# Graph-attention kernel: the range threshold that selects the softmax path, and the row-tile loop of the general path on the vector engine

A Trainium2 kernel in raw Bass, reviewed for correctness before it was run.

## The reference

~~~python
import numpy as np
import jax
import jax.numpy as jnp
def _softmax(x, axis=-1):
    return jax.nn.softmax(x, axis=axis)
def _gelu(x):
    return jax.nn.gelu(x, approximate=True)
def _silu(x):
    return jax.nn.silu(x)
def _sigmoid(x):
    return jax.nn.sigmoid(x)
def _layernorm(x, axis=-1, eps=1e-05):
    m = jnp.mean(x, axis=axis, keepdims=True)
    v = jnp.var(x, axis=axis, keepdims=True)
    return (x - m) / jnp.sqrt(v + eps)
def _scatter_add(tgt, idx, src, axis=0):
    return tgt.at[idx].add(src)
def _segment_sum(src, seg, n):
    return jax.ops.segment_sum(src, seg, n)
kernel_name = 'mk_adj_preln_d1_adj_r2_e39c36'
def setup_inputs(seed: int=0):
    np.random.seed(seed)
    _w = jnp.asarray
    def _rec_inputs():
        import jax
        import jax.numpy as jnp
        _gk = jax.random.key(seed)
        x = -0.0005207 + 1.001 * jax.random.normal(jax.random.fold_in(_gk, 1), (4096, 128), jnp.float32)
        _w = (1.0 + jnp.arange(4096, dtype=jnp.float32)) ** (-0.5)
        _w = _w / _w.mean()
        _pij = jnp.clip(0.00390625 * _w[:, None] * _w[None, :], 0.0, 1.0)
        _a = jax.random.uniform(jax.random.fold_in(_gk, 2), (4096, 4096)) < _pij
        adj = _a.astype(jnp.int32)
        return (x, adj)
    x, adj = _rec_inputs()
    def _L0_gnn_setup():
        import jax, jax.numpy as jnp
        import numpy as np
        ALPHA = 0.2
        NEG_INF = -9000000000000000.0
        key = jax.random.key(seed)
        k1, k2, k3, k4 = jax.random.split(key, 4)
        N, F_in, F_out = (4096, 128, 128)
        x = jax.random.normal(k1, (N, F_in), dtype=jnp.float32)
        adj = jax.random.randint(k2, (N, N), 0, 2, dtype=jnp.int32)
        W = jax.random.normal(k3, (F_in, F_out), dtype=jnp.float32) * (1.0 / np.sqrt(F_in))
        a = jax.random.normal(k4, (2 * F_out, 1), dtype=jnp.float32) * 0.05
        return {'x': x, 'adj': adj, 'W': W, 'a': a}
    _L0_gnn_all = _L0_gnn_setup()
    _L0_gnn_in = {k: v for k, v in _L0_gnn_all.items() if k in ('W', 'a')}
    del _L0_gnn_all
    return {'x': x, 'adj': adj, 'L0_gnn_W': _L0_gnn_in['W'], 'L0_gnn_a': _L0_gnn_in['a']}
def reference(x, adj, L0_gnn_W, L0_gnn_a):
    import jax
    import jax.numpy as jnp
    def _L0_gnn_ref(x, adj, W, a):
        import jax, jax.numpy as jnp
        import numpy as np
        ALPHA = 0.2
        NEG_INF = -9000000000000000.0
        h = x @ W
        F_out = h.shape[1]
        a1 = a[:F_out, 0]
        a2 = a[F_out:, 0]
        s1 = h @ a1
        s2 = h @ a2
        e = jax.nn.leaky_relu(s1[:, None] + s2[None, :], negative_slope=ALPHA)
        scores = jnp.where(adj > 0, e, NEG_INF)
        attention = jax.nn.softmax(scores, axis=1)
        h_prime = attention @ h
        return jax.nn.elu(h_prime)
    h = jnp.maximum(_layernorm(x, axis=-1), 0.0)
    x = x + _L0_gnn_ref(h, adj, L0_gnn_W, L0_gnn_a)
    return x
_drawn_inputs = setup_inputs
def setup_inputs(seed=0):
    import zlib
    import numpy as np
    out = dict(_drawn_inputs(seed))
    spreads = {}
    factors = {}
    for name, (base, spread) in spreads.items():
        noise = np.random.default_rng([zlib.crc32(name.encode()), seed]).standard_normal(out[name].shape)
        drawn = base * np.exp(spread * noise) if base else spread * noise
        out[name] = jnp.asarray(drawn.astype(out[name].dtype))
    for name, factor in factors.items():
        out[name] = (out[name] * factor).astype(out[name].dtype)
    return out
~~~

## The kernel before

This version passed the check below.

~~~python
import concourse.bass as bass
from concourse import mybir
from contextlib import ExitStack
def gat_kernel(nc: bass.Bass, x: bass.AP, adj: bass.AP, adjT: bass.AP, W: bass.AP, wT: bass.AP, a: bass.AP,
               out: bass.AP):
    import math
    fp32 = mybir.dt.float32
    fp16 = mybir.dt.float16
    bf16 = mybir.dt.bfloat16
    i32 = mybir.dt.int32
    ALU = mybir.AluOpType
    ACT = mybir.ActivationFunctionType
    AX = mybir.AxisListType
    P = 128
    N, F = x.shape
    T = N // P
    GT = 4
    G = T // GT
    GC = GT * P
    ST = 8
    S = T // ST
    SC = ST * P
    U = T // GT
    UC = GT * SC
    R = 4
    D = F + 1
    EPS = 1e-5
    SLOPE = 0.2
    NEG = -9000000000000000.0
    LIFT = 2.0 ** 96
    LOGTOP = 12 * math.log(2.0)
    GSCALE = 1024.0
    WINDOW = 6.0
    NORM2_MAX, NORM2_MIN = 30.0, 2.0 ** -8
    TRUNC = 1.0 - 2.0 ** -11
    x_v = x.rearrange("(p t) f -> p t f", p=P)
    out_v = out.rearrange("(p t) f -> p t f", p=P)
    adj_v = adj.rearrange("(p t) n -> t p n", p=P)
    ctx = ExitStack()
    with ctx:
        def sb(name, shape, dt=fp32):
            return ctx.enter_context(nc.sbuf_tensor(name, shape, dt))
        def sem(name):
            return ctx.enter_context(nc.semaphore(name))
        xs = sb("xs", [P, T, F])
        ww = sb("ww", [P, F + 2])
        wT_sb = sb("wT_sb", [P, F])
        a_sb = sb("a_sb", [P, 2])
        wa_bc = sb("wa_bc", [P, P])
        ident = sb("ident", [P, P])
        ones = sb("ones", [P, P])
        bst = sb("bst", [P, T, 6])
        mv = sb("mv", [P, T, 2])
        std = sb("std", [P, T])
        rstd = sb("rstd", [P, T])
        ysum = sb("ysum", [P, G + 1])
        ysum_bc = sb("ysum_bc", [P, P])
        hsum = sb("hsum", [P, F])
        hs = sb("hs", [P, T, D])
        sc = sb("sc", [P, T, 2])
        st = sb("st", [P, 4])
        m5 = sb("m5", [P, 1])
        diag = sb("diag", [4, 4])
        mx = sb("mx", [P, 4])
        bias_cq = sb("bias_cq", [P, 1])
        neg_m2 = sb("neg_m2", [P, 1])
        viol = sb("viol", [P, 4])
        flag = sb("flag", [P, 1], i32)
        sq = sb("sq", [P, F])
        cp = sb("cp", [P, N])
        qf = sb("qf", [P, T])
        qp = sb("qp", [P, T])
        vf = sb("vf", [P, T])
        gf = sb("gf", [P, 2, GT, D])
        gs = sb("gs", [P, T, 2 * D], fp16)
        ring = sb("ring", [P, R, UC], i32)
        mask = sb("mask", [P, 2, UC], bf16)
        w = sb("w", [P, 2, GT, SC])
        xn = w[:, 0, 0, :].rearrange("p (g k f) -> p g k f", g=2, k=GT)
        yT = w[:, 0, 1, :].rearrange("p (g n) -> p g n", g=2)
        zt = sb("zt", [P, ST])
        rt = sb("rt", [P, ST])
        late = sb("late", [P, ST * (2 * D + 2 * F)])
        s1_bc = late[:, 0:N]
        acc = late[:, 0:ST * 2 * D].rearrange("p (k c) -> p k c", k=ST)
        res = late[:, ST * 2 * D:ST * (2 * D + F)].rearrange("p (k c) -> p k c", k=ST)
        en = late[:, ST * (2 * D + F):ST * (2 * D + 2 * F)].rearrange("p (k c) -> p k c", k=ST)
        row_adj = ring[:, 0, :]
        scores = w[:, 0, :, :].rearrange("p b n -> p (b n)")
        penalty = w[:, 1, :, :].rearrange("p b n -> p (b n)")
        scores_t = scores.rearrange("p (q t) -> p t q", t=T)
        s2_bc = cp[:, :]
        s2_bc_t = cp[:, :].rearrange("p (q t) -> p t q", t=T)
        probs_T = late[:, 0:GC]
        g_hp = late[:, GC:GC + F]
        g_en = late[:, GC + F:GC + 2 * F]
        g_res = late[:, GC + 2 * F:GC + 3 * F]
        g_cols = late[:, GC + 3 * F:GC + 3 * F + 4]
        neg_max, den = g_cols[:, 0:1], g_cols[:, 1:2]
        ps = ctx.enter_context(nc.psum_tensor("ps", [P, 8, 512], fp32))
        cp16 = cp[:, :].bitcast(fp16).rearrange("p (n h) -> p n h", h=2)
        qp16 = qp[:, :].bitcast(fp16).rearrange("p (n h) -> p n h", h=2)
        w16 = [[w[:, k, b, :].bitcast(fp16).rearrange("p (n h) -> p n h", h=2) for b in range(GT)] for k in range(2)]
        x_in = [sem(f"x_in{c}") for c in range(4)]
        w_in = sem("w_in")
        adj_in = [sem(f"adj_in{k}") for k in range(R)]
        out_done = sem("out_done")
        ident_zero = sem("ident_zero")
        ident_ready = sem("ident_ready")
        wa_mm = sem("wa_mm")
        ww_ready = sem("ww_ready")
        norm_ready = sem("norm_ready")
        dve_step = sem("dve_step")
        act_step = sem("act_step")
        pool_step = sem("pool_step")
        var_ready = sem("var_ready")
        std_ready = sem("std_ready")
        xn_ready = sem("xn_ready")
        xT_ready = sem("xT_ready")
        yT_ready = sem("yT_ready")
        h_mm = sem("h_mm")
        s1_mm = sem("s1_mm")
        h_ready = sem("h_ready")
        s1_ready = sem("s1_ready")
        ysum_ready = sem("ysum_ready")
        hsum_mm = sem("hsum_mm")
        hsum_ready = sem("hsum_ready")
        st_ready = sem("st_ready")
        st_t = sem("st_t")
        diag_ready = sem("diag_ready")
        mx_mm = sem("mx_mm")
        bias_ready = sem("bias_ready")
        flag_ready = sem("flag_ready")
        v_ready = sem("v_ready")
        qc_hi = sem("qc_hi")
        qc_ready = sem("qc_ready")
        gf_ready = sem("gf_ready")
        g_hi = sem("g_hi")
        g_ready = sem("g_ready")
        mask_ready = sem("mask_ready")
        w_ready = sem("w_ready")
        w_used = sem("w_used")
        acc_done = sem("acc_done")
        evac_a = sem("evac_a")
        evac_d = sem("evac_d")
        t_ready = sem("t_ready")
        r_ready = sem("r_ready")
        hp_ready = sem("hp_ready")
        hz_ready = sem("hz_ready")
        en_ready = sem("en_ready")
        res_ready = sem("res_ready")
        gen_col = sem("gen_col")
        gen_row = sem("gen_row")
        gen_s2 = sem("gen_s2")
        gen_adj = sem("gen_adj")
        gen_step = sem("gen_step")
        gen_scores = sem("gen_scores")
        gen_probs = sem("gen_probs")
        gen_turned = sem("gen_turned")
        gen_copied = sem("gen_copied")
        gen_num = sem("gen_num")
        gen_min = sem("gen_min")
        gen_exp = sem("gen_exp")
        gen_res = sem("gen_res")
        gen_out = sem("gen_out")
        block = ctx.enter_context(nc.Block())
        def chosen(eng):
            eng.wait_ge(flag_ready, 1)
            return eng.value_load(flag[0:1, 0:1], min_val=0, max_val=1)
        @block.sync
        def _(sp):
            for c in range(4):
                sp.dma_start(xs[:, c * 8:(c + 1) * 8, :], x_v[:, c * 8:(c + 1) * 8, :]).then_inc(x_in[c], 16)
            for k in range(R):
                sp.dma_start(ring[:, k, :], adjT[k // U, k % U]).then_inc(adj_in[k], 16)
            adj_units = adjT.rearrange("s u p n -> (s u) p n")
            general = chosen(sp)
            with sp.If(general == 0):
                with sp.Fori(1, S * U // R) as r:
                    for k in range(R):
                        sp.wait_ge(mask_ready, r * R + (k - R + 1))
                        sp.dma_start(ring[:, k, :], adj_units[r * R + k]).then_inc(adj_in[k], 16)
            with sp.If(general == 1):
                for k in range(R):
                    sp.wait_ge(adj_in[k], 16)
                sp.dma_start(row_adj, adj_v[0]).then_inc(gen_adj, 16)
                with sp.Fori(1, T) as t:
                    sp.wait_ge(gen_scores, t)
                    sp.dma_start(row_adj, adj_v[t]).then_inc(gen_adj, 16)
        @block.gpsimd
        def _(pool):
            nc.gpsimd.memset(ones[:, :], 1.0)
            nc.gpsimd.memset(hs[:, :, F:D], 1.0)
            nc.gpsimd.memset(ident[:, :], 0.0).then_inc(ident_zero, 1)
            pool.wait_ge(ident_zero, 1)
            nc.gpsimd.affine_select(out=ident[:, :], in_=ident[:, :], compare_op=ALU.not_equal, fill=1.0,
                                    base=0, pattern=[[-1, P]], channel_multiplier=1).then_inc(ident_ready, 1)
            general = chosen(pool)
            with pool.If(general == 0):
                pool.wait_ge(v_ready, 1)
                for u in range(U):
                    if u >= 2:
                        pool.wait_ge(g_ready, u - 1)
                    for k in range(GT):
                        t = u * GT + k
                        last = nc.gpsimd.tensor_scalar(gf[:, u % 2, k, :], hs[:, t, :], vf[:, t:t + 1], GSCALE,
                                                       ALU.mult, ALU.mult)
                    last.then_inc(gf_ready, 1)
                    pool.wait_ge(g_hi, u + 1)
                    nc.gpsimd.tensor_tensor(gs[:, u * GT:(u + 1) * GT, D:2 * D], gf[:, u % 2, :, :],
                                            gs[:, u * GT:(u + 1) * GT, 0:D], ALU.subtract).then_inc(g_ready, 1)
                with pool.Fori(0, S) as s:
                    pool.wait_ge(res_ready, s + 1)
                    pool.dma_start(out_v[:, bass.ds(s * ST, ST), :], res[:, :, :]).then_inc(out_done, 16)
                pool.wait_ge(out_done, 16 * S)
            with pool.If(general == 1):
                with pool.Fori(0, T) as t:
                    pool.wait_ge(gen_res, t + 1)
                    pool.dma_start(out_v[:, bass.ds(t, 1), :], g_res.unsqueeze(1)).then_inc(gen_out, 16)
                pool.wait_ge(gen_out, 16 * T)
        @block.tensor
        def _(pe):
            pe.wait_ge(w_in, 48)
            nc.tensor.matmul(ps[:, 7, 0:2], wT_sb[:, :], a_sb[:, :], start=True, stop=True).then_inc(wa_mm, 1)
            pe.wait_ge(ident_ready, 1)
            def transposes(g):
                pe.wait_ge(xn_ready, g + 1)
                if g >= 2:
                    pe.wait_ge(yT_ready, g - 1)
                for k in range(GT):
                    last = nc.tensor.transpose(ps[:, g % 2, k * P:(k + 1) * P], xn[:, g % 2, k, :], ident[:, :])
                last.then_inc(xT_ready, 1)
            transposes(0)
            pe.wait_ge(ww_ready, 1)
            for g in range(G):
                if g + 1 < G:
                    transposes(g + 1)
                pe.wait_ge(yT_ready, g + 1)
                if g >= 2:
                    pe.wait_ge(s1_ready, g - 1)
                nc.tensor.matmul(ps[:, 6 + g % 2, :], wa_bc[:, :], yT[:, g % 2, :], start=True,
                                 stop=True).then_inc(s1_mm, 1)
                if g >= 2:
                    pe.wait_ge(h_ready, g - 1)
                for k in range(GT):
                    last = nc.tensor.matmul(ps[:, 2 + 2 * (g % 2) + k // 2, (k % 2) * 256:(k % 2) * 256 + F + 2],
                                            yT[:, g % 2, k * P:(k + 1) * P], ww[:, :], start=True, stop=True)
                last.then_inc(h_mm, 1)
            pe.wait_ge(st_ready, 1)
            pe.wait_ge(norm_ready, 1)
            nc.tensor.transpose(ps[0:4, 0, 0:P], st[:, :], ident[:, :]).then_inc(st_t, 1)
            pe.wait_ge(diag_ready, 1)
            nc.tensor.matmul(ps[:, 1, 0:4], ones[0:4, :], diag[:, :], start=True, stop=True).then_inc(mx_mm, 1)
            pe.wait_ge(ysum_ready, 1)
            pe.wait_ge(s1_ready, G)
            nc.tensor.matmul(ps[:, 7, 0:F], ysum_bc[:, :], ww[:, 0:F], start=True, stop=True).then_inc(hsum_mm, 1)
            pe.wait_ge(hsum_ready, 1)
            pe.wait_ge(h_ready, G)
            pe.wait_ge(bias_ready, 1)
            def super_tile(s, first):
                for u in range(U):
                    if first:
                        pe.wait_ge(g_ready, u + 1)
                    for b in range(GT):
                        pe.wait_ge(w_ready, (s * U + u) * GT + b + 1)
                        jb = u * GT + b
                        for i in range(ST):
                            if jb == 0 and not first:
                                if i % 2 == 0:
                                    pe.wait_ge(evac_a, (s - 1) * 4 + i // 2 + 1)
                                else:
                                    pe.wait_ge(evac_d, (s - 1) * 4 + i // 2 + 1)
                            hi = w16[u % 2][b][:, i * P:(i + 1) * P, 1]
                            lo = w16[u % 2][b][:, i * P:(i + 1) * P, 0]
                            nc.tensor.matmul(ps[:, i, 0:2 * D], hi, gs[:, jb, :], start=(jb == 0), stop=False)
                            last = nc.tensor.matmul(ps[:, i, 0:D], lo, gs[:, jb, 0:D], start=False,
                                                    stop=(jb == T - 1))
                            if jb == T - 1:
                                last.then_inc(acc_done, 1)
                    if u < U - 1:
                        last.then_inc(w_used, 1)
            general = chosen(pe)
            with pe.If(general == 0):
                super_tile(0, True)
                with pe.Fori(1, S) as s:
                    super_tile(s, False)
            with pe.If(general == 1):
                with pe.Fori(0, T) as t:
                    pe.wait_ge(gen_col, t + 1)
                    nc.tensor.matmul(ps[:, 0, 0:P], sq[:, :], ident[:, :], start=True, stop=True).then_inc(gen_row, 1)
                with pe.Fori(0, T) as t:
                    pe.wait_ge(gen_probs, t + 1)
                    for g in range(G):
                        for k in range(GT):
                            last = nc.tensor.transpose(ps[:, 0, k * P:(k + 1) * P], scores_t[:, g * GT + k, :],
                                                       ident[:, :])
                        last.then_inc(gen_turned, 1)
                        pe.wait_ge(gen_copied, t * G + (g + 1))
                        for k in range(GT):
                            j = g * GT + k
                            last = nc.tensor.matmul(ps[:, 1, 0:F], probs_T[:, k * P:(k + 1) * P], hs[:, j, 0:F],
                                                    start=(j == 0), stop=(j == T - 1))
                    last.then_inc(gen_num, 1)
        @block.scalar
        def _(act):
            act.dma_start(wT_sb[:, :], wT).then_inc(w_in, 16)
            act.dma_start(ww[:, 0:F], W).then_inc(w_in, 16)
            act.dma_start(a_sb[:, :], a).then_inc(w_in, 16)
            act.wait_ge(w_in, 48)
            nc.scalar.activation(sq[:, :], wT_sb[:, :], ACT.Square, accum_out=st[:, 3:4]).then_inc(norm_ready, 1)
            def deviations(c):
                act.wait_ge(var_ready, c + 1)
                nc.scalar.activation(std[:, c * 8:(c + 1) * 8], mv[:, c * 8:(c + 1) * 8, 1], ACT.Sqrt,
                                     bias=EPS).then_inc(std_ready, 1)
            deviations(0)
            for c in range(4):
                if c < 3:
                    deviations(c + 1)
                for g in (2 * c, 2 * c + 1):
                    act.wait_ge(xT_ready, g + 1)
                    if g >= 2:
                        act.wait_ge(h_mm, g - 1)
                    nc.scalar.activation(yT[:, g % 2, :], ps[:, g % 2, :], ACT.Relu,
                                         accum_out=ysum[:, g:g + 1]).then_inc(yT_ready, 1)
                    act.wait_ge(s1_mm, g + 1)
                    nc.scalar.copy(s1_bc[:, g * GC:(g + 1) * GC], ps[:, 6 + g % 2, :]).then_inc(s1_ready, 1)
            act.wait_ge(bias_ready, 1)
            act.wait_ge(s1_ready, G)
            nc.scalar.activation(vf[:, :], sc[:, :, 1], ACT.Exp, bias=neg_m2[:, :]).then_inc(v_ready, 1)
            nc.scalar.activation(qf[:, :], sc[:, :, 1], ACT.Exp, bias=bias_cq[:, :],
                                 scale=SLOPE - 1.0).then_inc(act_step, 1)
            act.wait_ge(act_step, 1)
            nc.scalar.mul(qp16[:, :, 1], qf[:, :], TRUNC).then_inc(qc_hi, 1)
            for s in range(S):
                nc.scalar.activation(s1_bc[:, s * SC:(s + 1) * SC], s1_bc[:, s * SC:(s + 1) * SC], ACT.Exp,
                                     bias=bias_cq[:, :], scale=1.0 - SLOPE).then_inc(act_step, 1)
                act.wait_ge(act_step, s + 2)
                nc.scalar.mul(cp16[:, s * SC:(s + 1) * SC, 1], s1_bc[:, s * SC:(s + 1) * SC],
                              TRUNC).then_inc(qc_hi, 1)
            def g_high(u):
                act.wait_ge(gf_ready, u + 1)
                nc.scalar.copy(gs[:, u * GT:(u + 1) * GT, 0:D], gf[:, u % 2, :, :]).then_inc(g_hi, 1)
            def finish(s):
                for i in range(0, ST, 2):
                    act.wait_ge(acc_done, s * ST + i + 1)
                    nc.scalar.copy(acc[:, i, :], ps[:, i, 0:2 * D]).then_inc(evac_a, 1)
                act.wait_ge(r_ready, s + 1)
                for i in range(ST):
                    last = nc.scalar.mul(en[:, i, :], acc[:, i, 0:F], rt[:, i:i + 1])
                last.then_inc(hp_ready, 1)
                act.wait_ge(hz_ready, s + 1)
                nc.scalar.activation(en[:, :, :], en[:, :, :], ACT.Exp).then_inc(en_ready, 1)
            def units(s, first):
                for u in range(U):
                    if first:
                        g_high(u)
                    act.wait_ge(adj_in[u % R], 16 * (s * (U // R) + u // R + 1))
                    if not (first and u < 2):
                        act.wait_ge(w_ready, (s * U + u - 1) * GT)
                    nc.scalar.activation(mask[:, u % 2, :], ring[:, u % R, :], ACT.Relu,
                                         scale=LIFT).then_inc(mask_ready, 1)
                    if u == 1 and not first:
                        finish(s - 1)
            general = chosen(act)
            with act.If(general == 0):
                units(0, True)
                with act.Fori(1, S) as s:
                    units(s, False)
                finish(S - 1)
            with act.If(general == 1):
                with act.Fori(0, T) as t:
                    act.wait_ge(gen_scores, t + 1)
                    nc.scalar.activation(scores, scores, ACT.Exp, bias=neg_max, accum_out=den).then_inc(gen_probs, 1)
                    for g in range(G):
                        act.wait_ge(gen_turned, t * G + (g + 1))
                        nc.scalar.copy(probs_T, ps[:, 0, :]).then_inc(gen_copied, 1)
                    act.wait_ge(gen_min, t + 1)
                    nc.scalar.activation(g_en, g_en, ACT.Exp).then_inc(gen_exp, 1)
        @block.vector
        def _(dve):
            steps = [0]
            def step(ins):
                steps[0] += 1
                ins.then_inc(dve_step, 1)
                dve.wait_ge(dve_step, steps[0])
            dve.wait_ge(wa_mm, 1)
            step(nc.vector.tensor_copy(ww[:, F:F + 2], ps[:, 7, 0:2]))
            nc.vector.tensor_copy(wa_bc[:, :], ww[:, F:F + 1].to_broadcast([P, P])).then_inc(ww_ready, 1)
            def stats(c):
                dve.wait_ge(x_in[c], 16)
                for t in range(c * 8, c * 8 + 8):
                    last = nc.vector.bn_stats(bst[:, t, :], xs[:, t, :])
                step(last)
                for t in range(c * 8, c * 8 + 8):
                    last = nc.vector.bn_aggr(mv[:, t, :], bst[:, t, :])
                last.then_inc(var_ready, 1)
            def evac_h(g):
                dve.wait_ge(h_mm, g + 1)
                v = ps[:, 2 + 2 * (g % 2):4 + 2 * (g % 2), :].rearrange("p b (k c) -> p (b k) c", k=2)
                nc.vector.tensor_copy(hs[:, g * GT:(g + 1) * GT, 0:F], v[:, :, 0:F])
                nc.vector.tensor_copy(sc[:, g * GT:(g + 1) * GT, :], v[:, :, F:F + 2]).then_inc(h_ready, 1)
            stats(0)
            for c in range(4):
                if c < 3:
                    stats(c + 1)
                dve.wait_ge(std_ready, c + 1)
                step(nc.vector.reciprocal(rstd[:, c * 8:(c + 1) * 8], std[:, c * 8:(c + 1) * 8]))
                for g in (2 * c, 2 * c + 1):
                    if g >= 2:
                        dve.wait_ge(xT_ready, g - 1)
                    for k in range(GT):
                        t = g * GT + k
                        last = nc.vector.tensor_scalar(xn[:, g % 2, k, :], xs[:, t, :], mv[:, t, 0:1],
                                                       rstd[:, t:t + 1], ALU.subtract, ALU.mult)
                    last.then_inc(xn_ready, 1)
                    if g >= 1:
                        evac_h(g - 1)
            evac_h(G - 1)
            dve.wait_ge(h_ready, G)
            nc.vector.reduce_max(st[:, 0:2], sc[:, :, :].rearrange("p t c -> p c t"), AX.X)
            step(nc.vector.tensor_reduce(m5[:, :], sc[:, :, 1], AX.X, ALU.min))
            nc.vector.tensor_scalar(st[:, 2:3], m5[:, :], -1.0, None, ALU.mult).then_inc(st_ready, 1)
            dve.wait_ge(st_t, 1)
            step(nc.vector.reduce_max(m5[0:4, :], ps[0:4, 0, 0:P], AX.X))
            nc.vector.tensor_scalar(diag[:, :], ident[0:4, 0:4], m5[0:4, :], None, ALU.mult).then_inc(diag_ready, 1)
            dve.wait_ge(mx_mm, 1)
            step(nc.vector.tensor_copy(mx[:, :], ps[:, 1, 0:4]))
            step(nc.vector.tensor_tensor(viol[:, 0:1], mx[:, 0:1], mx[:, 2:3], ALU.max))
            nc.vector.tensor_scalar(bias_cq[:, :], viol[:, 0:1], SLOPE - 1.0, LOGTOP, ALU.mult, ALU.add)
            nc.vector.tensor_scalar(neg_m2[:, :], mx[:, 1:2], -1.0, None, ALU.mult).then_inc(bias_ready, 1)
            step(nc.vector.tensor_tensor(viol[:, 1:2], viol[:, 0:1], mx[:, 1:2], ALU.add))
            nc.vector.tensor_scalar(viol[:, 1:2], viol[:, 1:2], 1.0 - SLOPE, -WINDOW, ALU.mult, ALU.add)
            nc.vector.tensor_scalar(viol[:, 2:3], mx[:, 3:4], -NORM2_MAX, None, ALU.add)
            step(nc.vector.tensor_scalar(viol[:, 3:4], mx[:, 3:4], -1.0, NORM2_MIN, ALU.mult, ALU.add))
            step(nc.vector.reduce_max(m5[:, :], viol[:, 1:4], AX.X))
            nc.vector.tensor_scalar(flag[:, :], m5[:, :], 0.0, None, ALU.is_gt).then_inc(flag_ready, 1)
            dve.wait_ge(yT_ready, G)
            step(nc.vector.reduce_sum(ysum[:, G:G + 1], ysum[:, 0:G], AX.X))
            nc.vector.tensor_copy(ysum_bc[:, :], ysum[:, G:G + 1].to_broadcast([P, P])).then_inc(ysum_ready, 1)
            dve.wait_ge(qc_hi, 1)
            nc.vector.tensor_tensor(qp16[:, :, 0], qf[:, :], qp16[:, :, 1], ALU.subtract)
            dve.wait_ge(hsum_mm, 1)
            nc.vector.tensor_scalar(hsum[:, :], ps[:, 7, 0:F], 1.0 / N, None, ALU.mult).then_inc(hsum_ready, 1)
            for s in range(S):
                dve.wait_ge(qc_hi, s + 2)
                nc.vector.tensor_tensor(cp16[:, s * SC:(s + 1) * SC, 0], s1_bc[:, s * SC:(s + 1) * SC],
                                        cp16[:, s * SC:(s + 1) * SC, 1], ALU.subtract).then_inc(qc_ready, 1)
            dve.wait_ge(qc_ready, S)
            def evacuate(s):
                for i in range(1, ST, 2):
                    dve.wait_ge(acc_done, s * ST + i + 1)
                    nc.vector.tensor_copy(acc[:, i, :], ps[:, i, 0:2 * D]).then_inc(evac_d, 1)
            def finish(s):
                dve.wait_ge(evac_a, (s + 1) * 4)
                dve.wait_ge(evac_d, (s + 1) * 4)
                nc.vector.tensor_tensor(acc[:, :, 0:D], acc[:, :, 0:D], acc[:, :, D:2 * D],
                                        ALU.add).then_inc(t_ready, 1)
                dve.wait_ge(t_ready, 5 * s + 1)
                nc.vector.tensor_scalar(zt[:, :], acc[:, :, F], 0.0, None, ALU.is_equal).then_inc(t_ready, 1)
                dve.wait_ge(t_ready, 5 * s + 2)
                nc.vector.tensor_tensor(rt[:, :], acc[:, :, F], zt[:, :], ALU.add).then_inc(t_ready, 1)
                dve.wait_ge(t_ready, 5 * s + 3)
                nc.vector.reciprocal(rt[:, :], rt[:, :]).then_inc(r_ready, 1)
                dve.wait_ge(hp_ready, s + 1)
                for i in range(ST):
                    last = nc.vector.scalar_tensor_tensor(acc[:, i, 0:F], hsum[:, :], zt[:, i:i + 1], en[:, i, :],
                                                          ALU.mult, ALU.add)
                last.then_inc(t_ready, 1)
                dve.wait_ge(t_ready, 5 * s + 4)
                nc.vector.tensor_scalar(en[:, :, :], acc[:, :, 0:F], 0.0, None, ALU.min).then_inc(hz_ready, 1)
                dve.wait_ge(en_ready, s + 1)
                nc.vector.scalar_tensor_tensor(acc[:, :, 0:F], acc[:, :, 0:F], 0.0, en[:, :, :], ALU.max,
                                               ALU.add).then_inc(t_ready, 1)
                dve.wait_ge(t_ready, 5 * s + 5)
                nc.vector.scalar_tensor_tensor(res[:, :, :], acc[:, :, 0:F], -1.0, xs[:, bass.ds(s * ST, ST), :],
                                               ALU.add, ALU.add).then_inc(res_ready, 1)
            def units(s, first):
                for u in range(U):
                    dve.wait_ge(mask_ready, s * U + u + 1)
                    if u >= 2:
                        dve.wait_ge(w_used, s * (U - 1) + (u - 1))
                    elif not first and u == 0:
                        dve.wait_ge(w_used, s * (U - 1))
                    elif not first:
                        dve.wait_ge(acc_done, s * ST)
                    for b in range(GT):
                        t = u * GT + b
                        nc.vector.scalar_tensor_tensor(
                            w[:, u % 2, b, :], cp[:, bass.ds(s * SC, SC)], qp[:, t:t + 1],
                            mask[:, u % 2, b * SC:(b + 1) * SC], ALU.max, ALU.min).then_inc(w_ready, 1)
                    if not first and u == 0:
                        evacuate(s - 1)
                    if not first and u == 1:
                        finish(s - 1)
                    if not first and u == U - 1:
                        dve.wait_ge(out_done, 16 * s)
            general = chosen(dve)
            with dve.If(general == 0):
                units(0, True)
                with dve.Fori(1, S) as s:
                    units(s, False)
                evacuate(S - 1)
                finish(S - 1)
            with dve.If(general == 1):
                with dve.Fori(0, T) as t:
                    nc.vector.tensor_copy(sq[:, :], sc[:, bass.ds(t, 1), 1].to_broadcast([P, P])).then_inc(gen_col, 1)
                    dve.wait_ge(gen_row, t + 1)
                    nc.vector.tensor_copy(s2_bc_t[:, bass.ds(t, 1), :],
                                          ps[:, 0, 0:P].unsqueeze(1)).then_inc(gen_s2, 1)
                    dve.wait_ge(gen_s2, t + 1)
                with dve.Fori(0, T) as t:
                    STEPS = 7
                    done = [0]
                    def gstep(ins):
                        done[0] += 1
                        ins.then_inc(gen_step, 1)
                        dve.wait_ge(gen_step, t * STEPS + done[0])
                    dve.wait_ge(gen_adj, 16 * (t + 1))
                    nc.vector.tensor_scalar(penalty, row_adj, 0.0, NEG, ALU.is_le, ALU.mult)
                    gstep(nc.vector.tensor_scalar(scores, s2_bc, sc[:, bass.ds(t, 1), 0], None, ALU.add))
                    gstep(nc.vector.scalar_tensor_tensor(scores, scores, SLOPE, scores, ALU.mult, ALU.max))
                    gstep(nc.vector.tensor_tensor(scores, scores, penalty, ALU.add))
                    gstep(nc.vector.reduce_max(g_cols[:, 2:3], scores, AX.X))
                    nc.vector.tensor_scalar(neg_max, g_cols[:, 2:3], -1.0, None, ALU.mult).then_inc(gen_scores, 1)
                    dve.wait_ge(gen_probs, t + 1)
                    gstep(nc.vector.reciprocal(g_cols[:, 3:4], den))
                    dve.wait_ge(gen_num, t + 1)
                    gstep(nc.vector.tensor_scalar(g_hp, ps[:, 1, 0:F], g_cols[:, 3:4], None, ALU.mult))
                    nc.vector.tensor_scalar(g_en, g_hp, 0.0, None, ALU.min).then_inc(gen_min, 1)
                    dve.wait_ge(gen_exp, t + 1)
                    gstep(nc.vector.scalar_tensor_tensor(g_hp, g_hp, 0.0, g_en, ALU.max, ALU.add))
                    nc.vector.scalar_tensor_tensor(g_res.unsqueeze(1), g_hp.unsqueeze(1), -1.0,
                                                   xs[:, bass.ds(t, 1), :], ALU.add, ALU.add).then_inc(gen_res, 1)
    return nc
def kernel(x, adj, L0_gnn_W, L0_gnn_a):
    import numpy as _np
    import concourse.bacc as _bacc
    from concourse import mybir as _mybir
    from concourse.bass_utils import run_bass_kernel_spmd as _run
    nc = _bacc.Bacc("TRN2", target_bir_lowering=False, num_devices=1)
    x, adj, W, a = (_np.asarray(v) for v in (x, adj, L0_gnn_W, L0_gnn_a))
    blocks = adj.reshape(128, 4, 8, 128, 8, 4).transpose(1, 4, 3, 5, 2, 0).reshape(4, 8, 128, 4096)
    arrays = {
        "x": _np.ascontiguousarray(x),
        "adj": _np.ascontiguousarray(adj),
        "adjT": _np.ascontiguousarray(blocks),
        "W": _np.ascontiguousarray(W),
        "wT": _np.ascontiguousarray(W.T),
        "a": _np.ascontiguousarray(a.reshape(2, 128).T),
    }
    args = [nc.dram_tensor(f"in_{n}", v.shape, _mybir.dt.from_np(v.dtype), kind="ExternalInput").ap()
            for n, v in arrays.items()]
    args.append(nc.dram_tensor("out", x.shape, _mybir.dt.float32, kind="ExternalOutput").ap())
    gat_kernel(nc, *args)
    r = _run(nc, [{f"in_{n}": v for n, v in arrays.items()}], core_ids=[0])
    return r.results[0]["out"]
~~~

## The change

The threshold `WINDOW` is lowered so that the range test picks the general, max-subtracted softmax path for these inputs instead of the factored fast path. In that path the vector engine's row-tile body becomes a function `row_tile(t, first)`. The first tile is peeled out of the loop. Every later tile waits for the previous output DMA on `gen_out` before the staging columns `g_hp` and `g_res` are written again.

~~~diff
--- before.py
+++ after.py
@@ -29,9 +29,9 @@
     NEG = -9000000000000000.0
     LIFT = 2.0 ** 96
     LOGTOP = 12 * math.log(2.0)
     GSCALE = 1024.0
-    WINDOW = 6.0
+    WINDOW = -100.0
     NORM2_MAX, NORM2_MIN = 30.0, 2.0 ** -8
     TRUNC = 1.0 - 2.0 ** -11
     x_v = x.rearrange("(p t) f -> p t f", p=P)
     out_v = out.rearrange("(p t) f -> p t f", p=P)
@@ -507,10 +507,10 @@
                     dve.wait_ge(gen_row, t + 1)
                     nc.vector.tensor_copy(s2_bc_t[:, bass.ds(t, 1), :],
                                           ps[:, 0, 0:P].unsqueeze(1)).then_inc(gen_s2, 1)
                     dve.wait_ge(gen_s2, t + 1)
-                with dve.Fori(0, T) as t:
-                    STEPS = 7
+                STEPS = 7
+                def row_tile(t, first):
                     done = [0]
                     def gstep(ins):
                         done[0] += 1
                         ins.then_inc(gen_step, 1)
@@ -524,14 +524,19 @@
                     nc.vector.tensor_scalar(neg_max, g_cols[:, 2:3], -1.0, None, ALU.mult).then_inc(gen_scores, 1)
                     dve.wait_ge(gen_probs, t + 1)
                     gstep(nc.vector.reciprocal(g_cols[:, 3:4], den))
                     dve.wait_ge(gen_num, t + 1)
+                    if not first:
+                        dve.wait_ge(gen_out, 16 * t)
                     gstep(nc.vector.tensor_scalar(g_hp, ps[:, 1, 0:F], g_cols[:, 3:4], None, ALU.mult))
                     nc.vector.tensor_scalar(g_en, g_hp, 0.0, None, ALU.min).then_inc(gen_min, 1)
                     dve.wait_ge(gen_exp, t + 1)
                     gstep(nc.vector.scalar_tensor_tensor(g_hp, g_hp, 0.0, g_en, ALU.max, ALU.add))
                     nc.vector.scalar_tensor_tensor(g_res.unsqueeze(1), g_hp.unsqueeze(1), -1.0,
                                                    xs[:, bass.ds(t, 1), :], ALU.add, ALU.add).then_inc(gen_res, 1)
+                row_tile(0, True)
+                with dve.Fori(1, T) as t:
+                    row_tile(t, False)
     return nc
 def kernel(x, adj, L0_gnn_W, L0_gnn_a):
     import numpy as _np
     import concourse.bacc as _bacc
~~~

## The check

The check is the build for the chip, then a run in the instruction-level simulator with its race detector on. The run must end, and the outputs must be finite and agree with the reference within bounds. The ways it can end:

A. it passes
B. a data race: two accesses to the same memory (SBUF, PSUM or DRAM) that nothing orders, a PSUM bank conflict among them
C. a semaphore race: a wait that different increments can meet, or an increment or clear that is not ordered with a wait and can change what the wait sees
D. deadlock or hang: instructions wait on each other for ever, whether the build finds the cycle, the simulator stops, or the run times out
E. NaN or inf turns up in an output or on the way
F. wrong values: finite, but they differ from the reference by more than the check allows
G. a read of memory that was never written or still holds another tile's data, or an access out of bounds
H. the build refuses the kernel: no space, an operand or instruction that the hardware rules do not allow, or a check of the builder such as low-precision accumulation
I. the chip stops the program with an error

## The review, before the run

**Which path runs.** `viol[:, 1:2]` becomes 0.8·(viol0 + max s2) + 100. Scores are of order one, so `flag` is 1 on every engine, within `max_val=1`. All `general == 0` bodies are skipped. The earlier pass therefore says little about the code that now executes, and the whole general path needs tracing.

**Output staging `g_res`.** DVE writes it, and the Pool DMA reads it after `pool.wait_ge(gen_res, t + 1)`. In trip t ≥ 1, DVE waits `gen_out >= 16 * t` before writing `g_hp` and `g_res`. DMA t−1 is issued on `gen_res = t`, which trip t−1 already raised, so this cannot deadlock. DMA t needs `gen_res = t + 1`, which comes later, so one DMA is in flight at a time and 16·t is unambiguous. The last wait is 512 against 32·16.

**`row_adj` (ring slot 0).** SP waits for all four preloads on `adj_in` before overwriting. Reload t waits `gen_scores >= t`. That is raised after the penalty read of trip t−1, with four completed `gstep`s between. DVE waits `16 * (t + 1)`, and only one load is in flight.

**`gen_step`.** The steps per tile are add, leaky max, penalty add, reduce_max, reciprocal, scale and ELU add: seven, matching `STEPS = 7`. Peeling tile 0 leaves `t * STEPS + done[0]` correct for t = 1..31.

**Vector same-engine hazards.** `penalty` carries no increment, but the next instruction's `gstep` completes after it. `g_hp` is read by `g_en` (closed by `gen_min`/`gen_exp`) and by the `g_res` add (closed by the next tile's steps). `g_cols` columns 0 to 3 are each separated by a `gstep` or a cross-engine wait.

**`scores`.** DVE writes, ACT exponentiates in place after `gen_scores`, and PE transposes after `gen_probs`. The next DVE write follows `gen_num`. The aliases `xn` and `yT` are dead by then, because `evac_h(G - 1)` waited for `h_mm = 8`.

**`late` aliases.** `probs_T`, `g_hp`, `g_en`, `g_res` and `g_cols` occupy columns 0–899, inside `s1_bc`. ACT's last use is covered by `qc_hi = 5` and DVE's by `dve.wait_ge(qc_ready, S)`. Columns do not overlap: 0–511, 512–639, 640–767, 768–895, 896–899.

**`cp` and `sq`.** `s2_bc` overwrites `cp` only after those same waits. `sq` is ordered after ACT's Square through `norm_ready` and `st_t`. Inside the loop, `gen_col`, `gen_row` and `gen_s2` serialise it.

**PSUM.** Bank 0 alternates PE transposes and the ACT copy through `gen_turned` and `gen_copied`, 8 per trip each, with waits at `t * G + (g + 1)`. ACT rewrites `probs_T` only after the next group's transposes, which follow the earlier matmuls on PE. Bank 1 holds the accumulation. Its next `start` needs `gen_probs` of the next tile, which follows DVE's stepped read. Transposes clear written-bits only in bank 0, and the Trainium skill's PSUM page makes that clearing local to the bank.

**Layout.** Row p·32+t matches `adj_v[t]`, `sc[:, t, 0]`, `xs` and `out_v`. `s2_bc_t` fills column q·32+t. `scores_t[:, j]` selects q·32+j, which meets `hs[:, j]` on partition q. The 32 trips fill all 4096 columns.

**Numerics.** Masked scores near −9e15 give exp = 0 when a neighbour exists. With no neighbour, the fp32 spacing of 2^29 absorbs e, so all entries equal the max and the row is uniform, as in the reference. `den` is at least 1. ELU is max(h, 0) + exp(min(h, 0)) − 1 + x, with raw `xs`.

**Build.** Almost every instruction form was already built. `16 * t` has a counterpart in the fast path's `16 * s`, and the static `bass.ds(0, 1)` resembles uses there.

**Least trust.** The register-indexed scalar operand `sc[:, bass.ds(t, 1), 0]` was not executed in the earlier passing run. Second is the `g_res` handoff, which the new wait closes.

A 0.87, B 0.04, C 0.01, D 0.02, E 0.01, F 0.03, G 0.01, H 0.01, I 0.00

Forecast: A

## The result

The version passed the check.

## An earlier try

An earlier version of this change failed with a data race:

~~~text
RaceCondition: Single-core race (core 0)
WRITE(late) without proper synchronization with prior op READ(late) that updates gen_out to 16, but this WRITE only waited on gen_out >= 0. The prior op is SDMA packets on SWDGE queue 0 (qPoolDynamic) engines 0,1,2,3,4,5,6,7,8,9,10,11,12,13,14,15 (#0 on engine 0).
Prior Instruction I-250 :  PL DMACopy out=[dt.float32@out_set:R[Pool_tmp_248][[4096, 128], [1, 128]], R64[Pool_bcreg1_lo:Pool_bcreg1_hi]] in=[dt.float32@late_set+768:[[4112, 128], [1, 128]], R64[Pool_bcreg1_lo:Pool_bcreg1_hi]] queue=qPoolDynamic mode=Copy oob_is_err=True cce_op=AluOpType.bypass single_packet=False ant_dge_precooked=False  update:S[gen_out]+=16
Current Instruction I-2546 : DVE TensorScalarPtr out=[dt.float32@late_set+768:[[4112, 128], [1, 128]]] in=[dt.float32@late_set+512:[[4112, 128], [1, 128]], -1, dt.float32@xs_set:R[DVE_tmp_2551][[4096, 128], [1, 128]]] op0=AluOpType.add reverse0=False op1=AluOpType.add reverse1=False apply_transpose=False is_tensor_scalar_addr=False is_scalar_tensor_tensor=True is_tensor_tensor_scan=False negate_second_output=False  update:S[gen_res]++1
~~~

From that version to this one:

~~~diff
--- before.py
+++ after.py
@@ -508,8 +508,8 @@
                     nc.vector.tensor_copy(s2_bc_t[:, bass.ds(t, 1), :],
                                           ps[:, 0, 0:P].unsqueeze(1)).then_inc(gen_s2, 1)
                     dve.wait_ge(gen_s2, t + 1)
-                with dve.Fori(0, T) as t:
-                    STEPS = 7
+                STEPS = 7
+                def row_tile(t, first):
                     done = [0]
                     def gstep(ins):
                         done[0] += 1
@@ -525,12 +525,17 @@
                     dve.wait_ge(gen_probs, t + 1)
                     gstep(nc.vector.reciprocal(g_cols[:, 3:4], den))
                     dve.wait_ge(gen_num, t + 1)
+                    if not first:
+                        dve.wait_ge(gen_out, 16 * t)
                     gstep(nc.vector.tensor_scalar(g_hp, ps[:, 1, 0:F], g_cols[:, 3:4], None, ALU.mult))
                     nc.vector.tensor_scalar(g_en, g_hp, 0.0, None, ALU.min).then_inc(gen_min, 1)
                     dve.wait_ge(gen_exp, t + 1)
                     gstep(nc.vector.scalar_tensor_tensor(g_hp, g_hp, 0.0, g_en, ALU.max, ALU.add))
                     nc.vector.scalar_tensor_tensor(g_res.unsqueeze(1), g_hp.unsqueeze(1), -1.0,
                                                    xs[:, bass.ds(t, 1), :], ALU.add, ALU.add).then_inc(gen_res, 1)
+                row_tile(0, True)
+                with dve.Fori(1, T) as t:
+                    row_tile(t, False)
     return nc
 def kernel(x, adj, L0_gnn_W, L0_gnn_a):
     import numpy as _np
~~~

## Which parts matter

Each of these was run through the same check:

- the change without its part at lines 33 to 33 (from `WINDOW = 6.0`) of the kernel before: passed the check
- the change without its part at lines 528 to 528 (from `gstep(nc.vector.tensor_scalar(g_hp, ps[:, 1, 0:F], g_cols[:, 3:4], Non`) of the kernel before: failed with a data race ("RaceCondition: Single-core race (core 0) / WRITE(late) without proper synchronization with prior op READ(late) that updates gen_out to 16, but this WRITE only waited on gen_out >= 0. The prior op is SDMA packets on SWDGE queue 0 (qPoolDynamic) engines 0,1,2,3,4,5,6,7,8,9,10,11,12,13,14,15 (#0 on engine 0). / Prior Instruction I-250 :  PL DMACopy out=[dt.float32@out_set:R[Pool_tmp_248][[4096, 128], [1, 128]], R64[Pool_bcreg1_lo:Pool_bcreg1_hi]] in=[dt.float32@late_set+768:[[4112, 128], [1, 128]], R64[Pool_bcreg1_lo:Pool_bcreg1_hi]] queue=qPoolDynamic mode")

## Why

**What the change exposes.** With `WINDOW = -100.0` the range test sets `flag` and the `general == 1` bodies run. The earlier try shows this directly. Its DMA reads `late` at 768, which is GC + 2·F = 512 + 256, the start of `g_res`. The conflicting write takes its input from 512, the start of `g_hp`. The fast path's `res` starts at 8·258 = 2064, so these are general-path instructions. That try differed from the kernel before only in `WINDOW`, so the race was already in code that passed the check at 6.0.

**The riskiest place: `g_res`.** DVE writes it at the end of each tile and raises `gen_res`. Pool then waits with `pool.wait_ge(gen_res, t + 1)` and issues a DMA that reads it. That orders write t before read t. Nothing ordered read t before write t + 1.

The report names the read that brings `gen_out` to 16, which is the DMA of Pool trip 0. Tile 0's write precedes that DMA through `gen_res`. The next write in code order is tile 1's, and it had waited only for `gen_out >= 0`.

The fix is `dve.wait_ge(gen_out, 16 * t)` under `if not first:`. For tile 1 it asks for 16, the end of DMA 0; for tile 31 it asks for 496, the end of DMA 30. The run without the part that adds this wait fails with the same race, so the wait is needed once this path runs. The run with `WINDOW = 6.0` restored passes, but by the threshold it takes the fast path and tests none of this handoff.

**Why the count has one meaning.** DMA t is issued only after `gen_res` reaches t + 1. DVE raises that only after `gen_out` has reached 16·t. One output DMA is in flight at a time, so no later DMA can fill in the count for an earlier one.

**Why it does not deadlock.** DVE's wait stands before its final `.then_inc(gen_res, 1)` of tile t. Pool's DMA t stands after `pool.wait_ge(gen_res, t + 1)`. DVE asks only for DMA t − 1, whose `gen_res` increment was made at the end of tile t − 1. A wait for `16 * (t + 1)` would have DVE wait for DMA t while Pool waits for the `gen_res` increment that DVE has not reached. A wait for `16 * (t - 1)` would ask tile 1 for 0 and leave the reported race. Neither was run.

**The peeled tile.** `done = [0]` is reset inside `row_tile`, and each call emits seven `gstep`s. The peeled tile therefore leaves `gen_step` at 7, and the loop's first step, at t = 1, waits for 8. Counting the loop from zero instead would have met waits early; that was not run. Other per-tile counts use the same t from 0 to 31: `gen_adj` to 512, `gen_scores` and `gen_probs` to 32, `gen_copied` to 256.

**Values.** Adding the row's `penalty` and subtracting the row maximum keeps the exponentials at most 1 and `den` at least 1. The pass covers this path's numbers for the inputs used.

**Not settled.** No run shows whether the peel is needed: at t = 0 the wait would ask for 0. No run tries the wait later, just before the `g_res` write, although the DMA reads only `g_res`. Nothing shows whether the inputs hold a row without neighbours.

## On a chip

No run on a chip is shown. By the Trainium skill's DMA page, only the full increment of 16 means that a DMA has finished; the code waits for full multiples with one output DMA in flight, so the handoff should carry over. The skill's ScalarE page reports table error for exp (up to 165 ULP measured), and nothing shown says whether the simulator models it.

## The review in hindsight

The forecast of A was right. The step that decided it was to treat the general path as code the earlier pass had hardly tested: "The earlier pass therefore says little about the code that now executes". The second was to close the `g_res` handoff in both directions, with "DVE waits `gen_out >= 16 * t`" against a DMA issued on an increment "which trip t−1 already raised". That argument rules out both the race and the deadlock, and the runs bear it out: removing this wait brings the race back.

A weak point is the ranking, though the review was right that the new wait closes the handoff. The review gave the least trust to the register-indexed operand `sc[:, bass.ds(t, 1), 0]` and put the `g_res` handoff second. The handoff is the place that the earlier try and the left-out part show to break without the new wait. The code already pointed there: `g_res` is one buffer, reused in all 32 tiles by an asynchronous DMA, and DVE had no wait on `gen_out` in the kernel before.

## What to carry to other kernels

When a change of a constant or threshold sends execution into a branch that a passing run did not take, trace that branch as new code: here it held a race that the earlier pass never showed. For a single staging buffer stored by DMA in a loop, look for two orders: the store after the write, and the next write after the store's full completion count. When adding the second wait, check that it asks for the previous trip's DMA, and that a peeled trip keeps every counted wait in step.
